# A change to a kernel

A Trainium2 kernel in Tile. Each change is traced through the code before it is run; then its result is given, and at the end why.

## The inputs

The reference program's inputs, by name, type and shape:

~~~text
x: float32 [32, 512, 64]
adj: float32 [512, 512]
L0_gnn_weight_self: float32 [64, 64]
L0_gnn_weight_neighbor: float32 [64, 64]
L0_gnn_bias: float32 [64]
L1_gnn_net_params: float32 [8192]
L2_gnn_W: float32 [64, 64]
L2_gnn_a: float32 [128]
L3_gnn_Wh: float32 [8, 64, 128]
L3_gnn_bh: float32 [8, 128]
L3_gnn_W_out: float32 [1024, 64]
L3_gnn_b_out: float32 [64]
~~~

## The kernel

This version passes the check below. Parts that the changes do not touch are left out, as marked.

~~~python
from contextlib import ExitStack
import concourse.bass as bass
import concourse.tile as tile
from concourse import mybir
from concourse.masks import make_identity
from concourse._compat import with_exitstack
F32 = mybir.dt.float32
AF = mybir.ActivationFunctionType
OP = mybir.AluOpType
AX = mybir.AxisListType
PSUM = bass.MemoryType.PSUM
P = 128
# ... lines 13 to 17 left out
def fast_form(
    ctx: ExitStack,
# ... lines 20 to 34 left out
):
    nc = tc.nc
    B, N, F = x.shape
    C = N // P
    H, _, D = w_heads.shape
    G = min(8, B)
    NG = B // G
    F2 = 2 * F
    Q = P // 32
    const = ctx.enter_context(tc.tile_pool(name="const", bufs=1))
    xpool = ctx.enter_context(tc.tile_pool(name="xpool", bufs=1))
    tiny = ctx.enter_context(tc.tile_pool(name="tiny", bufs=4))
# ... lines 47 to 52 left out
    early = ctx.enter_context(tc.tile_pool(name="early", bufs=1))
    setup_ctx = ExitStack()
    setup = setup_ctx.enter_context(tc.tile_pool(name="setup", bufs=1))
# ... lines 56 to 58 left out
    def load_x(g, k, step):
        nc.sync.dma_start(
            xs[g][:, k : k + step],
            x[g * G + k : g * G + k + step].rearrange("b (p c) f -> p b c f", c=C),
# ... lines 63 to 66 left out
    def load_blockdiag(src, name):
        t = setup.tile([P, F2], F32, name=name)
# ... lines 69 to 86 left out
    wh_sb = const.tile([P, H, D], F32, name="wh_sb")
# ... lines 88 to 96 left out
    wo_sb = const.tile([P, H, F], F32, name="wo_sb")
    nc.sync.dma_start(wo_sb, w_out.rearrange("(h d) f -> d h f", d=D))
    bh_raw = setup.tile([H, D], F32, name="bh_raw")
    nc.gpsimd.dma_start(bh_raw, b_heads)
    wgv = setup.tile([P, F + 1], F32, name="wgv")
    bh = const.tile([P, H], F32, name="bh")
    m2 = const.tile([P, H, F], F32, name="m2")
    bh01 = const.tile([P, H], F32, name="bh01")
    wa1 = setup.tile([P, P], F32, name="wa1")
    adj_t_ctx = ExitStack()
    adj_t_pool = adj_t_ctx.enter_context(tc.tile_pool(name="adjt", bufs=1))
# ... lines 108 to 110 left out
    BC = B * C
# ... lines 112 to 114 left out
    least_out = const.tile([P, B // 2], F32, name="least_out")
# ... lines 116 to 120 left out
    def scales():
# ... lines 122 to 145 left out
        nc.scalar.copy(urow, ps)
# ... lines 147 to 164 left out
    def halves(k):
        return slice(k * F, (k + 1) * F)
    def row_pair(name):
        return pairs_of[0].tile([P, 2, N], F32, name=name, tag="row")
    acc_of, pairs_of = [], []
    def acc(name, shape):
        return acc_of[0].tile(shape, F32, name=name, tag=acc_of[1])
# ... lines 172 to 178 left out
    def order_adj():
        for c in range(C):
            (nc.vector.tensor_copy if c % 2 == 0 else nc.scalar.copy)(
                adj_p[:, c], adj_raw[:, c].rearrange("p (q k) -> p k q", k=C)
            )
    def transpose_adj(ps):
        for k in range(C):
# ... lines 186 to 188 left out
            nc.scalar.copy(adj_t[:, k, :], pt)
    def gat_weights():
        pw = acc("wgT_ps", [P, F2])
        nc.tensor.transpose(pw, wg2, ident)
        for k in range(2):
            nc.scalar.copy(wgv[halves(k), :F], pw[halves(k), halves(k)])
# ... lines 195 to 197 left out
        nc.scalar.copy(wa, pa)
# ... lines 199 to 201 left out
        nc.vector.scalar_tensor_tensor(size, wa, -1.0, wa, op0=OP.mult, op1=OP.max)
        pz = acc("size_ps", [P, 2])
        nc.tensor.matmul(pz, lhsT=wa1, rhs=size, start=True, stop=True)
        nc.vector.tensor_scalar(
            sound[:, :2], pz, 2 * E_MAX, None, op0=OP.is_le
        )
        nc.vector.tensor_scalar(wa1, wa1, wa[:, 0:1], None, op0=OP.mult)
    def flow_weights():
        whT = pairs_of[0].tile([P, H, 2, F], F32, name="whT", tag="row")
        pt = acc("whT_ps", [P, H, F])
        for h in range(H):
            nc.tensor.transpose(pt[:, h], wh_sb[:F, h, :], ident[:F, :F])
        for k in range(2):
            nc.scalar.copy(whT[:, :, k], pt)
        pm = acc("m2_ps", [P, H, F])
        for h in range(H):
            nc.tensor.matmul(
                pm[:, h],
                lhsT=whT[:, h].rearrange("p k f -> p (k f)"),
                rhs=whT[:, h, 0],
                start=True,
                stop=True,
            )
        nc.scalar.copy(m2, pm)
        pb = acc("bh_ps", [P, H])
        nc.tensor.transpose(pb, bh_raw, ident[:H, :H])
        nc.scalar.copy(bh, pb)
        nc.scalar.mul(bh01, pb, 0.01)
        nc.vector.tensor_reduce(
            least[:, BC : BC + 1], m2.rearrange("p h f -> p (h f)"), AX.X, OP.min,
            apply_absolute_value=True,
        )
    def pair_transpose(ps_pool, sb_tile, h, tag, evac, ps_tag="ps"):
        pt = ps_pool.tile([P, N], F32, name=f"{tag}_ps", tag=ps_tag)
        for c in range(C):
            nc.tensor.transpose(pt[:, c * P : (c + 1) * P], h[:, c], ident)
# ... lines 238 to 244 stand in the diff
        nc.gpsimd.memset(t, 0.0)
    ones = const.tile([P, 32], F32, name="ones32")
    nc.gpsimd.memset(ones, 1.0)
    class Pair:
        def begin(self):
            self.p = {}
            self.top = tops[0]
            tops.append(tops.pop(0))
        def features(self, step):
            pass
        def make_hx(self):
            pass
# ... lines 257 to 262 stand in the diff
        def y_pe(self):
            pass
        def y_act(self):
            pass
        def y_dve(self):
            pass
        def back(self):
            pass
        def back_dve(self):
            pass
        def back_pool(self):
            pass
        def store(self):
            pass
        def scores(self, r):
            g, x = self.terms()
            ps = ps_s.tile([P, 2, N], F32, name="s_ps", tag="s")
            self.s_ps[r] = ps
            for k in range(2):
                nc.tensor.matmul(
                    ps[:, k], lhsT=g[halves(k), r * P : (r + 1) * P], rhs=x[halves(k), :],
                    start=True, stop=True,
                )
        def maxima(self, r):
            if r == 0:
                self.begin()
            ps = self.s_ps.pop(r)
            self.p[r] = pbuf.tile([P, 2, N], F32, name="p_att")
            for k in range(2):
                at = k * C + r
                nc.vector.tensor_tensor_reduce(
                    out=self.p[r][:, k], in0=ps[:, k], in1=flow_neg[:, r], scale=-1.0,
                    scalar=BIG, op0=OP.add, op1=OP.min, accum_out=self.top[:, at : at + 1],
                )
        def spread_out(self):
            t = tiny.tile([P, 32], F32, name="top_t")
# ... lines 299 to 319 left out
        def values(self, j):
            if j == 0:
                self.av = ps_v.tile([P, N], F32, name="av")
            for k in range(2):
                nc.tensor.matmul(
                    self.av[halves(k), :],
# ... lines 326 to 329 left out
        def totals(self):
# ... lines 331 to 339 left out
            nc.scalar.copy(self.tot, ps)
        def totals_out(self):
            self.parts = tiny.tile([P, 2, 8], F32, name="parts")
            rows = self.tot.rearrange("(k e r) n -> k e r n", k=2, e=2)
            for e, queue in enumerate((nc.sync, nc.scalar)):
                queue.dma_start(
                    self.parts[:, e], rows[:, e, 0].rearrange("k (g i) -> k g i", i=8)
                )
        def recips(self):
            self.rec = tiny.tile([P, 8], F32, name="rec_flow")
            nc.vector.tensor_reduce(
                self.rec, self.parts.rearrange("p e i -> p i e"), AX.X, OP.add
            )
            nc.vector.reciprocal(self.rec, self.rec)
        def recips_out(self):
            self.rec_row = dram.tile([2, N], F32, name="rec_row")
            nc.sync.dma_start(
                self.rec_row.rearrange("k (g i) -> (k g) i", i=8), self.rec
            )
        def recips_in(self):
            self.recb = wk.tile([P, N], F32, name="recb")
            for k in range(2):
                nc.sync.dma_start(
                    self.recb[halves(k), :], self.rec_row[k : k + 1, :].to_broadcast([F, N])
                )
        def normalize(self):
            self.o = wk.tile([P, N], F32, name="o_att")
            nc.vector.tensor_tensor(self.o, self.av, self.recb, OP.mult)
    class Heads(Pair):
        hn = {}
        hs = {}
        hd = {}
        hx = {}
        cat = {}
        def __init__(self, b, i):
            self.b, self.i = b, i
            self.s_ps = {}
        def features(self, step):
            b = self.b
            if self.i:
                return
            mean, rstd = (t[:, b % 2] for t in flow_stats[b // 2])
# ... lines 382 to 388 stand in the diff
                        scale=1.0,
                    )
            elif step == 1:
                h = Heads.hn[b]
                for c in range(C):
                    nc.scalar.mul(h[:, c], h[:, c], rstd[:, c : c + 1])
            elif step == 2:
                h = Heads.hn[b]
                hs = Heads.hs[b] = early.tile([P, C, 2, F], F32, name="hs3", bufs=2)
                for c in range(C):
# ... lines 399 to 405 stand in the diff
                    least[:, b * C : (b + 1) * C], Heads.hn[b], AX.X, OP.max
                )
# ... lines 408 to 426 stand in the diff
                        "p h f -> p (h f)"
                    ),
                    rhs=u.x[halves(k), :],
                    start=True,
                    stop=True,
                )
            for k in range(2):
                u = self.pair[k]
                u.g = early.tile([P, N], F32, name="g", bufs=3)
                nc.scalar.copy(u.g, pss[k])
        def y_pe(self):
            self.y = []
            for k in range(2):
                ps = ps_m.tile([P, N], F32, name="y_ps", tag="m")
                nc.tensor.matmul(
                    ps, lhsT=wh_sb[halves(k), 2 * self.i + k, :], rhs=self.o[halves(k), :],
                    start=True, stop=True,
                )
                self.y.append(ps)
        def y_act(self):
            self.cat = row_pair("cat")
            for k in range(2):
                h = 2 * self.i + k
                nc.scalar.activation(
                    self.cat[:, k], self.y[k], AF.Identity, bias=bh01[:, h : h + 1], scale=0.01
                )
                Heads.cat[self.b, h] = self.cat[:, k]
        def y_dve(self):
            for k in range(2):
                h = 2 * self.i + k
                nc.vector.scalar_tensor_tensor(
                    self.cat[:, k], self.y[k], bh[:, h : h + 1], self.cat[:, k],
                    op0=OP.add, op1=OP.max,
                )
        def terms(self):
            return self.g, self.x
        def v(self, k, j):
            return self.hnv[:, j, :]
        def less_next(self, k, j):
            return self.hdv[:, j // 2]
    class Out(Pair):
# ... lines 468 to 483 stand in the diff
        def make_v(self):
            ps = ps_m.tile([P, C, P], F32, name="gV_ps", tag="m")
            for c in range(C):
                nc.tensor.transpose(ps[:, c], self.gT[:, c * P : (c + 1) * P], ident)
            self.gV = wk.tile([P, C, P], F32, name="gV", bufs=1)
            nc.scalar.copy(self.gV, ps)
            self.gD = wk.tile([P, C // 2, P], F32, name="gD", bufs=1)
            nc.vector.tensor_tensor(
                self.gD, ps[:, 0::2], self.gV[:, 1::2], OP.subtract
            )
# ... lines 494 to 499 stand in the diff
            )
        def terms(self):
            return self.gs, self.gs
        def v(self, k, j):
            return self.gV[:, j, halves(k)]
        def less_next(self, k, j):
            return self.gD[:, j // 2, halves(k)]
        def y_act(self):
            nc.scalar.activation(self.o, self.o, AF.Identity, bias=b_out2, scale=1.0)
        def back(self):
            self.ps = ps_m.tile([P, C, 2, F], F32, name="back_ps", tag="m")
            for c in range(C):
                nc.tensor.transpose(self.ps[:, c], self.o[:, c * P : (c + 1) * P], ident)
            y = row_pair("y")
            self.y, self.w = (
                y[:, k].rearrange("p (c k f) -> p c k f", k=2, c=C) for k in range(2)
            )
            nc.scalar.activation(self.w, self.ps, AF.Copy, bias=-1.0, scale=0.01)
        def back_dve(self):
            nc.vector.scalar_tensor_tensor(
                self.y, self.ps, -1.0, self.w, op0=OP.add, op1=OP.max
            )
        def back_pool(self):
            for k in range(2):
                nc.gpsimd.tensor_tensor(
                    self.y[:, :, k], self.y[:, :, k],
                    xs[self.b // G][:, self.b % G + k], OP.add,
                )
        def store(self):
            for k in range(2):
                nc.sync.dma_start(
                    out[self.b + k].rearrange("(p c) f -> p c f", c=C), self.y[:, :, k]
                )
    def any_zero():
        def across(src, rows, name):
            ps = ps_m.tile([P, P], F32, name=name, tag="m")
            n = src.shape[0]
            nc.tensor.transpose(ps[:rows, :n], src, ident[:n, :n])
            return ps[:rows, :n]
        own = tiny.tile([P, 1], F32, name="own")
        nc.vector.tensor_reduce(own, least, AX.X, OP.min)
        two = tiny.tile([1, 2], F32, name="two")
        nc.vector.tensor_reduce(two[:, 0:1], across(own, 1, "own_ps"), AX.X, OP.min)
        best = tiny.tile([B // 2, 2], F32, name="best")
        nc.vector.tensor_reduce(
            best,
            across(least_out, B // 2, "out_ps").rearrange("b (k f) -> b k f", k=2),
            AX.X, OP.max,
        )
        worst = tiny.tile([B // 2, 1], F32, name="worst")
        nc.vector.tensor_reduce(worst, best, AX.X, OP.min)
        nc.vector.tensor_reduce(
            two[:, 1:2], across(worst, 1, "worst_ps"), AX.X, OP.min
        )
        flag = tiny.tile([1, 1], F32, name="flag")
        nc.vector.tensor_reduce(flag, two, AX.X, OP.min)
        nc.vector.scalar_tensor_tensor(
            again, flag, 0.0, unsound, op0=OP.is_equal, op1=OP.max
        )
    def planned(units, products):
        class Nothing:
            def __getattr__(self, name):
                return lambda *args: None
        nothing = Nothing()
        def period(t):
            def unit(lag):
                return units[t - lag] if 0 <= t - lag < len(units) else nothing
            now, ahead = unit(0), unit(-1)
            for r in range(2, C):
                now.scores(r)
            unit(3).recips_in()
            unit(4).y_pe()
# ... lines 572 to 579 stand in the diff
            for r in range(2, C):
                now.maxima(r)
            now.spread_out()
            now.spread_in()
            for r in range(2):
                ahead.scores(r)
            unit(4).y_dve()
# ... lines 587 to 618 stand in the diff
    flow = []
# ... lines 620 to 639 stand in the diff
    flow_stats = [None] * (B // 2)
    with (
        tc.tile_pool(name="pairs_a", bufs=H + 3) as pairs,
        tc.tile_pool(name="ln_a", bufs=3) as lnp,
        tc.tile_pool(name="h_a", bufs=6) as hap,
        tc.tile_pool(name="work_a", bufs=2) as work,
        tc.tile_pool(name="ps_a", bufs=4, space=PSUM) as ps_t,
        tc.tile_pool(name="ps_o", bufs=2, space=PSUM) as ps_o,
        tc.tile_pool(name="ps_g", bufs=2, space=PSUM) as ps_g,
    ):
        M = B // 2
        def pair_of(i):
            b = 2 * i
            return xs[b // G][:, b % G : b % G + 2]
        def centre(to, i):
            x4 = pair_of(i)
            mean = tiny.tile([P, 2, C], F32, name="mean", bufs=B // 2 + 12)
            nc.vector.tensor_reduce(mean, x4, AX.X, OP.add)
            nc.vector.tensor_scalar(mean, mean, 1.0 / F, None, op0=OP.mult)
            nc.vector.tensor_tensor(
                to, x4, mean[:, :, :, None].to_broadcast([P, 2, C, F]), OP.subtract
            )
            return mean
        class Norm:
            def __init__(self, i):
                self.i = i
            def a(self):
                self.h = hap.tile([P, C, 2, F], F32, name="hn")
                self.hv = self.h.rearrange("p c k f -> p k c f")
                centre(self.hv, self.i)
            def square(self):
                self.sq = lnp.tile([P, 2, C, F], F32, name="sq")
                nc.scalar.activation(self.sq, self.hv, AF.Square)
            def relu(self):
                for k in range(2):
                    nc.vector.scalar_tensor_tensor(
                        self.hv[:, k], self.hv[:, k], 0.0,
                        self.rstd[:, k, :, None].to_broadcast([P, C, F]),
                        op0=OP.max, op1=OP.mult,
                    )
        class Spread:
            def __init__(self):
                self.var = tiny.tile([P, 4, 2, C], F32, name="var")
                self.norms = []
            def add(self, n):
                nc.vector.tensor_reduce(self.var[:, len(self.norms)], n.sq, AX.X, OP.add)
                self.norms.append(n)
            def root(self):
                self.m = len(self.norms)
                if self.m:
                    self.std = tiny.tile([P, 4, 2, C], F32, name="std")
                    nc.scalar.activation(
                        self.std[:, : self.m], self.var[:, : self.m], AF.Sqrt,
                        bias=eps, scale=1.0 / F,
                    )
            def turn(self):
                if self.m:
                    rstd = tiny.tile([P, 4, 2, C], F32, name="rstd", bufs=B // 2 + 9)
                    nc.vector.reciprocal(rstd[:, : self.m], self.std[:, : self.m])
                    for j, n in enumerate(self.norms):
                        n.rstd = rstd[:, j]
        def neighbours(lhs):
            p = ps_t.tile([P, N], F32, name="nt_ps", tag="ps")
            for k in range(C):
                nc.tensor.matmul(
                    p, lhsT=lhs(k), rhs=adj_t[:, k, :], start=(k == 0), stop=(k == C - 1)
# ... lines 706 to 717 stand in the diff
            for c in range(C):
                for i, (t, w) in enumerate(terms):
                    nc.tensor.matmul(
                        p[:, c],
                        lhsT=t[:, c * P : (c + 1) * P],
                        rhs=w,
                        start=(i == 0),
                        stop=(i == len(terms) - 1),
                    )
            return p
        class Gat:
            def __init__(self, i, h):
                self.i, self.h = i, h
            def flip(self):
                self.ht = flipped(self.h, "ht2")
            def prepare(self):
                self.wh_ps = [
                    ps_t.tile([P, C, F + 1], F32, name="wh_ps", tag="ps") for b in range(2)
                ]
                for b in range(2 * C):
                    for k in range(2):
                        nc.tensor.matmul(
                            self.wh_ps[b // C][halves(k), b % C],
                            lhsT=self.ht[halves(k), b * F : (b + 1) * F],
                            rhs=wgv[halves(k), :], start=True, stop=True,
                        )
                e1 = ps_t.tile([P, N], F32, name="e1_ps", tag="ps")
                for k in range(2):
                    nc.tensor.matmul(
                        e1[halves(k), :], lhsT=wa1[halves(k), :F], rhs=self.ht[halves(k), :],
                        start=True, stop=True,
                    )
                self.v = work.tile([P, 2 * C, F + 1], F32, name="v")
                self.q = tiny.tile([P, 2 * C], F32, name="q")
                for b in range(2):
                    e2 = self.wh_ps[b][:, :, F]
# ... lines 754 to 765 left out
            def scores(self, part):
                self.s = getattr(self, "s", []) + [row_pair("s") for b in range(C // 2)]
# ... lines 768 to 772 left out
            def values(self, rows=range(C)):
# ... lines 774 to 777 left out
                for r in rows:
                    for b in range(2 * C):
                        for k in range(2):
                            nc.tensor.matmul(
                                self.acc[k][:, r],
                                lhsT=self.s[b // 2][halves(k), b % 2, r * P : (r + 1) * P],
                                rhs=self.v[halves(k), b],
# ... lines 785 to 789 left out
            def read(self):
                rec = tiny.tile([P, 2, C], F32, name="rec")
                self.sq = o = work.tile([P, 2, C, F], F32, name="o")
# ... lines 793 to 798 left out
            def rest(self):
                o = self.sq
                e = row_pair("e")[:, 0].rearrange("p (k c f) -> p k c f", k=2, c=C)
                nc.scalar.activation(e, o, AF.Exp)
                x4 = pair_of(self.i)
                nc.vector.scalar_tensor_tensor(x4, o, 0.0, x4, op0=OP.max, op1=OP.add)
                nc.vector.scalar_tensor_tensor(x4, e, 1.0, x4, op0=OP.min, op1=OP.add)
                self.mean = centre(o, self.i)
                nc.scalar.activation(o, o, AF.Square)
                ended.append(self)
        n0, n1, n2, gat = {}, {}, {}, {}
        ended = []
        nt1b, z, po0 = {}, {}, {}
        def make(store, i):
            if 0 <= i < M:
                store[i] = Norm(i)
                return store[i]
        acc_of[:] = ps_t, "ps"
        pairs_of[:] = [pairs]
        def start():
            n = make(n0, 0)
            n.a()
            n.square()
            s = Spread()
            s.add(n)
            s.root()
            s.turn()
            n.relu()
            order_adj()
            transpose_adj(ps_t)
        def ends(i):
            po = project([(nt1b.pop(i), wl2[1])], "po1b")
            x4 = pair_of(i)
            for k in range(2):
                nc.vector.scalar_tensor_tensor(
                    x4[:, k], po[:, :, k, :], 0.0, x4[:, k], op0=OP.max, op1=OP.add
# ... lines 835 to 841 stand in the diff
            l0, l1 = 0 <= k < M, 0 <= k - 2 < M
            if l0:
                x2 = pair_of(k).rearrange("p k c f -> p (k c) f")
                nc.gpsimd.tensor_tensor(
                    x2, x2, bias0_b[:, None, :].to_broadcast([P, 2 * C, F]), OP.add
                )
            if k - 3 in nt1b:
                nt1b[k - 3] = copied(nt1b[k - 3], "nt1b")
            if k - 1 in po0:
                x4 = pair_of(k - 1)
                nc.vector.tensor_tensor(
                    x4, x4, po0.pop(k - 1).rearrange("p c k f -> p k c f"), OP.add
                )
            some = []
            n = make(n1, k - 1)
            if n:
                n.a()
                n.square()
                some.append(n)
            if l1:
                h = n1.pop(k - 2).h
                nt1 = copied(neighbours(lambda c: h[:, c]), "nt1")
            if k - 4 in n2:
                gat[k - 4] = Gat(k - 4, n2.pop(k - 4).h)
                gat[k - 4].flip()
            u = gat.pop(k - 5, None)
            if u:
                u.scores(0)
            if k - 3 in nt1b:
                ends(k - 3)
            if l0:
                h0 = n0.pop(k).h
                ht0 = flipped(h0, "ht0")
            n = make(n2, k - 3)
            if n:
                n.a()
                n.square()
                some.append(n)
# ... lines 880 to 888 left out
            if n:
                n.a()
                n.square()
                some.append(n)
# ... lines 893 to 910 left out
            if l1:
                nt1b[k - 2] = neighbours(lambda c: z[:, c, :])
# ... lines 913 to 916 left out
        def fill(n):
            p = ps_t.tile([P, N], F32, name="fill_ps", tag="ps")
            for i in range(n):
                nc.tensor.matmul(p, lhsT=ident, rhs=adj_t[:, 0, :], start=True, stop=True)
        def drain():
            g2, g1, g0 = gat.pop(M - 4), Gat(M - 3, n2.pop(M - 3).h), None
            nt1b[M - 2] = copied(nt1b[M - 2], "nt1b")
            h = n1.pop(M - 1).h
# ... lines 925 to 934 left out
            nt1b[M - 1] = neighbours(lambda c: z[:, c, :])
            s = Spread()
            s.add(n)
            u = ended.pop()
            s.add(u)
            s.root()
            nt1b[M - 1] = copied(nt1b[M - 1], "nt1b")
            g2.values(range(C // 2))
            g1.weigh()
            s.turn()
            n.relu()
            flow_stats[u.i] = u.mean, u.rstd
            g0 = Gat(M - 2, n2.pop(M - 2).h)
            ends(M - 1)
            n = make(n2, M - 1)
            n.a()
            n.square()
            g2.values(range(C // 2, C))
            g1.scores(0)
            g0.flip()
            g2.read()
            g1.scores(1)
            g0.prepare()
            fill(3)
            s = Spread()
            s.add(n)
            s.root()
            g1.values()
            s.turn()
            n.relu()
            last = Gat(M - 1, n2.pop(M - 1).h)
            last.flip()
            g0.weigh()
            g2.rest()
            g0.scores(0)
            g1.read()
            last.prepare()
            g0.scores(1)
            fill(6)
            g0.values()
            last.weigh()
            g1.rest()
# ... lines 977 to 983 stand in the diff
            fill(3)
            last.values()
            g0.rest()
            s.add(g1)
            last.read()
            last.rest()
            fill(6)
            s.add(g0)
            s.add(last)
            s.root()
            s.turn()
            for n in (g2, g1, g0, last):
                flow_stats[n.i] = n.mean, n.rstd
        mask_t = [
            setup.tile([P, C, N], F32, name=f"mask{b}", tag=("raw", "mask")[b])
            for b in range(2)
        ]
        def edges():
            for b in range(2):
                for k in range(2):
                    blocks = mask_t[b][:, k::2]
                    nc.vector.tensor_scalar(
                        blocks[halves(k)], adj_t[halves(k), b * C // 2 : (b + 1) * C // 2],
                        0.0, None, op0=OP.is_gt,
                    )
                    nc.sync.dma_start(blocks[halves(1 - k)], blocks[halves(k)])
        with tc.manual_schedule(
            engines={
                mybir.EngineType.PE,
                mybir.EngineType.DVE,
                mybir.EngineType.Activation,
            }
        ):
            start()
            begun = {
                0: gat_weights,
                1: edges,
                2: masks,
                3: flow_weights,
                4: scales,
            }
            for c in range(C):
                begun[6 + 2 * c] = lambda c=c: judge_rows(c)
            begun[7 + 2 * C] = judge
            for k in range(M + 1):
                slot(k, begun.get(k))
# ... lines 1030 to 1036 stand in the diff
        tc.tile_pool(name="dram", bufs=4, space=bass.MemoryType.DRAM)
    )
    ps_s = ctx.enter_context(tc.tile_pool(name="ps_s", bufs=2, space=PSUM))
    ps_m = ctx.enter_context(tc.tile_pool(name="ps_m", bufs=2, space=PSUM))
    ps_g = ctx.enter_context(tc.tile_pool(name="ps_g", bufs=1, space=PSUM))
    ps_v = ctx.enter_context(tc.tile_pool(name="ps_v", bufs=1, space=PSUM))
    acc_of[:] = ps_m, "m"
    with tc.manual_schedule(
        engines={
            mybir.EngineType.PE,
            mybir.EngineType.DVE,
            mybir.EngineType.Activation,
            mybir.EngineType.Pool,
            mybir.EngineType.SP,
        }
    ):
        for k in range(-1, len(flow) + ROOM):
            flow_period(k)
@with_exitstack
def general_form(
    ctx: ExitStack,
    tc: tile.TileContext,
    x: bass.AP,
    adj: bass.AP,
    w_self: bass.AP,
    w_nbr: bass.AP,
    bias0: bass.AP,
    net_params: bass.AP,
    w_gat: bass.AP,
    a_gat: bass.AP,
    w_heads: bass.AP,
    b_heads: bass.AP,
    w_out: bass.AP,
    b_out: bass.AP,
    out: bass.AP,
):
    nc = tc.nc
    B, N, F = x.shape
    C = N // P
    H, _, D = w_heads.shape
    G = min(8, B)
    NG = B // G
    F2 = 2 * F
    const = ctx.enter_context(tc.tile_pool(name="const", bufs=1))
    xpool = ctx.enter_context(tc.tile_pool(name="xpool", bufs=1))
    tiny = ctx.enter_context(tc.tile_pool(name="tiny", bufs=4))
    adj_p = const.tile([P, C, C, P], F32, name="adj_p")
    setup_ctx = ExitStack()
    setup = setup_ctx.enter_context(tc.tile_pool(name="setup", bufs=1))
# ... lines 1086 to 1088 left out
    for g in range(NG):
# ... lines 1090 to 1092 left out
        xs.append(xg)
    def load_blockdiag(src, name):
        t = const.tile([P, F2], F32, name=name)
# ... lines 1096 to 1115 left out
    wh_sb = const.tile([P, H, D], F32, name="wh_sb")
# ... lines 1117 to 1121 left out
    wo_sb = const.tile([P, H, F], F32, name="wo_sb")
    nc.gpsimd.dma_start(wo_sb, w_out.rearrange("(h d) f -> d h f", d=D))
    bh_raw = setup.tile([H, D], F32, name="bh_raw")
# ... lines 1125 to 1134 left out
    wgT2 = const.tile([P, F2], F32, name="wgT2")
    bh = const.tile([P, H], F32, name="bh")
    adj_t_ctx = ExitStack()
    adj_t_pool = adj_t_ctx.enter_context(tc.tile_pool(name="adjt", bufs=1))
    adj_t = adj_t_pool.tile([P, C, N], F32, name="adj_t")
    with tc.tile_pool(name="ps_setup", bufs=2, space=PSUM) as ps:
# ... lines 1141 to 1149 left out
        nc.tensor.transpose(pb[:, :H], bh_raw, ident[:H, :H])
        nc.vector.tensor_copy(bh, pb[:, :H])
# ... lines 1152 to 1170 left out
    def norm(pool, g, j, st):
        mean, rstd = st
        h = pool.tile([P, C, 2, F], F32, name="hn")
# ... lines 1174 to 1193 left out
    with (
        tc.tile_pool(name="ln_a", bufs=2) as lnp,
        tc.tile_pool(name="h_a", bufs=G // 2 + 2) as hap,
        tc.tile_pool(name="work_a", bufs=3) as wk,
        tc.tile_pool(name="ps_a", bufs=4, space=PSUM) as ps_t,
        tc.tile_pool(name="ps_o", bufs=4, space=PSUM) as ps_o,
    ):
        def neighbours(lhs, tag):
            p = ps_t.tile([P, N], F32, name=f"{tag}_ps", tag="ps")
# ... lines 1203 to 1207 left out
            nc.scalar.copy(t, p)
            return t
        def project(terms, tag):
            p = ps_o.tile([P, C, 2, F], F32, name=tag, tag="po")
            for c in range(C):
                for i, (t, w) in enumerate(terms):
# ... lines 1214 to 1221 left out
        for g in range(NG):
# ... lines 1223 to 1231 left out
            for j, h in enumerate(hs):
                ht = pair_transpose(ps_t, wk, h, "ht0", nc.vector.tensor_copy)
# ... lines 1234 to 1240 left out
            for j in range(G // 2):
                h = norm(hap, g, j, st)
                nt = neighbours(lambda k: h[:, k], "nt1")
                for i, w in enumerate(wl2):
                    po = project([(nt, w)], f"po1_{i}")
                    if i < len(wl2) - 1:
                        z = wk.tile([P, C, F2], F32, name="z")
# ... lines 1248 to 1254 left out
            gat_stats.append(stats(lnp, g))
    adj_t_ctx.close()
    setup_ctx.close()
    soft = ctx.enter_context(tc.tile_pool(name="soft", bufs=2))
    wk = ctx.enter_context(tc.tile_pool(name="work_b", bufs=2))
    ps_s = ctx.enter_context(tc.tile_pool(name="ps_s", bufs=2, space=PSUM))
    ps_t = ctx.enter_context(tc.tile_pool(name="ps_t", bufs=2, space=PSUM))
    ps_v = ctx.enter_context(tc.tile_pool(name="ps_v", bufs=2, space=PSUM))
    ps_p = ctx.enter_context(tc.tile_pool(name="ps_p", bufs=2, space=PSUM))
    cap_ctx = ExitStack()
    cap_pool = cap_ctx.enter_context(tc.tile_pool(name="cap", bufs=1))
# ... lines 1266 to 1272 left out
    class Unit:
# ... lines 1274 to 1295 left out
        def transpose(self, j):
            if j == 0:
                self.pt = soft.tile([P, C, N], F32, name="pt_att")
            ps = ps_t.tile([P, N], F32, name="pt_ps")
# ... lines 1300 to 1303 left out
            nc.scalar.copy(self.pt[:, j, :], ps)
# ... lines 1305 to 1338 left out
    class Gat(Unit):
        pair = {}
        def __init__(self, b):
            self.b = b
        def prep(self):
            b = self.b
            k = b % 2
            if k == 0:
# ... lines 1347 to 1352 left out
                pv = ps_p.tile([P, C, F2], F32, name="wh_ps", tag="ps")
# ... lines 1354 to 1358 left out
                wh = wk.tile([P, C, F2], F32, name="wh2")
                nc.scalar.copy(wh, pv)
# ... lines 1361 to 1368 left out
                Gat.pair = {"wht": wht, "wh": wh, "e1": e1}
            q = Gat.pair
# ... lines 1371 to 1375 left out
            nc.scalar.copy(self.e2, pe2)
# ... lines 1377 to 1397 left out
    class Head(Unit):
        wide = True
        cat = {}
        hx = {}
        def __init__(self, b, h):
            self.b, self.h = b, h
        def prep(self):
            b, h = self.b, self.h
            k = b % 2
            if h == 0:
                if k == 0:
                    hn = norm(wk, b // G, (b % G) // 2, flow_stats[b // G])
                    Head.hx[b // 2] = pair_transpose(
                        ps_p, wk, hn, "hx", nc.vector.tensor_copy
                    )
                Head.cat[b] = []
            rows = slice(k * F, (k + 1) * F)
            hx = Head.hx[b // 2][rows, :]
            w = wh_sb[rows, h, :]
            pt = ps_p.tile([P, N], F32, name="hT_ps", tag="ps")
            nc.tensor.matmul(pt, lhsT=w, rhs=hx, start=True, stop=True)
# ... lines 1419 to 1421 left out
            for c in range(C):
                nc.tensor.matmul(
                    pv[:, c], lhsT=hx[:, c * P : (c + 1) * P], rhs=w, start=True, stop=True
                )
            self.hV = wk.tile([P, C, D], F32, name="hV", bufs=4)
            nc.scalar.copy(self.hV, pv)
# ... lines 1428 to 1433 left out
        def end(self):
            o = wk.tile([P, N], F32, name="o_att")
            nc.scalar.activation(o, self.av, AF.Identity, bias=bh[:, self.h : self.h + 1])
            cat = wk.tile([P, N], F32, name="cat", bufs=H + 5)
            nc.vector.scalar_tensor_tensor(cat, o, 0.01, o, op0=OP.mult, op1=OP.max)
            Head.cat[self.b].append(cat)
    class Out(Unit):
        def __init__(self, b):
            self.b = b
        def prep(self):
            cat = Head.cat[self.b]
            pt = ps_p.tile([F, N], F32, name="g_ps", tag="ps")
            for h in range(H):
                nc.tensor.matmul(
                    pt, lhsT=wo_sb[:, h, :], rhs=cat[h], start=(h == 0), stop=(h == H - 1)
                )
            self.gT = wk.tile([F, N], F32, name="gT")
            nc.vector.tensor_copy(self.gT, pt)
            pv = ps_p.tile([P, C, F], F32, name="gV_ps", tag="ps")
            for c in range(C):
                nc.tensor.transpose(pv[:, c], self.gT[:, c * P : (c + 1) * P], ident[:F, :F])
            self.gV = wk.tile([P, C, F], F32, name="gV")
            nc.scalar.copy(self.gV, pv)
        def front(self, r):
            if r == 0:
                self.begin()
            flow_rows(self, r, self.gT[:, r * P : (r + 1) * P], self.gT)
        def v(self, j):
            return self.gV[:, j, :]
        def end(self):
            o = wk.tile([P, C, F], F32, name="o_out")
            nc.vector.tensor_tensor(
                o, self.av, b_out_b[:, None, :].to_broadcast([P, C, F]), OP.add
            )
            nc.vector.scalar_tensor_tensor(o, o, 0.01, o, op0=OP.mult, op1=OP.max)
            xb = xs[self.b // G][:, self.b % G]
            nc.vector.tensor_tensor(xb, xb, o, OP.add)
            nc.sync.dma_start(out[self.b].rearrange("(p c) f -> p c f", c=C), xb)
    LAG = 3
    def run(units):
        units = units + [None] * 3
        units[0].prep()
        for k in range(len(units) * C):
# ... lines 1477 to 1481 left out
            for back, step in ((C + LAG, "transpose"), (C + LAG + 1, "values")):
                if k >= back:
                    u, j = divmod(k - back, C)
                    if units[u]:
                        getattr(units[u], step)(j)
            if r == 1 and i + 1 < len(units) and units[i + 1]:
                units[i + 1].prep()
    run([Gat(b) for b in range(B)])
    cap_ctx.close()
    with tc.tile_pool(name="ln_c", bufs=1) as lnp:
        flow_stats = [stats(lnp, g) for g in range(NG)]
    order = []
    for b in range(B):
        for h in range(H):
            order.append(Head(b, h))
            if h == 2 and b > 0:
                order.append(Out(b - 1))
    order += [None, None, None, Out(B - 1)]
    run(order)
def gnn_stack_kernel(tc: tile.TileContext, *args: bass.AP):
    nc = tc.nc
    with tc.tile_pool(name="flag", bufs=1) as pool:
# ... lines 1504 to 1514 left out
def kernel(**inputs):
# ... lines 1516 to 1522 left out
    for name in _INS:
        a = _np.ascontiguousarray(inputs[name])
        arrays[f"in_{name}_dram"] = a
        args.append(
            nc.dram_tensor(
# ... lines 1528 to 1531 left out
    args.append(nc.dram_tensor("out_0_dram", shape, _mybir.dt.float32, kind="ExternalOutput").ap())
# ... lines 1533 to 1536 left out
~~~

## The check

Each version is built for the chip and then run in the instruction-level simulator with its race detector on. The run must end, and the outputs must be finite and agree with the reference within bounds. A version can fail by a data race, a semaphore race, a deadlock, NaN or inf, wrong values, a read of memory that it has not written, or a refusal by the build. The simulator fills memory that was never written with NaN and refuses most reads of bytes that still belong to an earlier tile. Tile gives a tile its slot at its first write; tiles of one tag take their slots in the order in which the code first writes them, while other ready work may be reordered; a deadlock over slots is found when the kernel is built.

## Change 1, to the kernel above

~~~diff
--- before.py
+++ after.py
@@ -238,7 +238,7 @@
         t = sb_tile(tag)
         evac(t, pt)
         return t
-    LATE = 6
+    LATE = 7
     ROOM = 6
     tops = [const.tile([P, 32], F32, name=f"top{i}") for i in range(2)]
     for t in tops:
@@ -257,6 +257,8 @@
         def make_g(self):
             pass
         def make_gs(self):
+            pass
+        def judge_product(self):
             pass
         def make_v(self):
             pass
@@ -382,7 +384,7 @@
             if step == 0:
                 less = tiny.tile([P, C], F32, name="less")
                 nc.scalar.mul(less, mean, -1.0)
-                h = Heads.hn[b] = early.tile([P, C, F], F32, name="hn3", bufs=3)
+                h = Heads.hn[b] = early.tile([P, C, F], F32, name="hn3", bufs=5)
                 for c in range(C):
                     nc.scalar.activation(
                         h[:, c], xs[b // G][:, b % G, c], AF.Relu, bias=less[:, c : c + 1],
@@ -399,7 +401,7 @@
                     nc.scalar.mul(
                         hs[:, c], h[:, c, None].to_broadcast([P, 2, F]), root_d[:, c : c + 1]
                     )
-                d = Heads.hd[b] = early.tile([P, C // 2, F], F32, name="hd3", bufs=3)
+                d = Heads.hd[b] = early.tile([P, C // 2, F], F32, name="hd3", bufs=5)
                 nc.gpsimd.tensor_tensor(d, h[:, 0::2], h[:, 1::2], OP.subtract)
             else:
                 nc.vector.tensor_reduce(
@@ -408,19 +410,18 @@
         def make_hx(self):
             if self.i == 0:
                 Heads.hx[self.b] = pair_transpose(
-                    acc_of[0], lambda n: early.tile([P, N], F32, name=n, bufs=2),
+                    acc_of[0], lambda n: early.tile([P, N], F32, name=n, bufs=4),
                     Heads.hs.pop(self.b), "hx", nc.scalar.copy, acc_of[1],
                 )
         def make_g(self):
-            if self.i % 2:
+            if self.b % 2:
                 return
-            b = self.b
             pss = [acc("g_ps", [P, N]) for k in range(2)]
             for k in range(2):
                 u = self.pair[k]
-                u.x = Heads.hx[b]
-                u.hnv = Heads.hn[b]
-                u.hdv = Heads.hd[b]
+                u.x = Heads.hx[u.b]
+                u.hnv = Heads.hn[u.b]
+                u.hdv = Heads.hd[u.b]
                 nc.tensor.matmul(
                     pss[k],
                     lhsT=m2[halves(k), 2 * u.i : 2 * u.i + 2, :].rearrange(
@@ -468,16 +469,15 @@
         def __init__(self, b):
             self.b = b
             self.s_ps = {}
-        def product(self, i):
-            if i == 0:
+        def product(self, h):
+            if h == 0:
                 self.gps = ps_g.tile([P, N], F32, name="gT_ps")
-            for h in range(2 * i, 2 * i + 2):
-                for k in range(2):
-                    nc.tensor.matmul(
-                        self.gps[halves(k), :], lhsT=wo_sb[:, h, :],
-                        rhs=Heads.cat.pop((self.b + k, h)),
-                        start=(h == 0), stop=(h == H - 1),
-                    )
+            for k in range(2):
+                nc.tensor.matmul(
+                    self.gps[halves(k), :], lhsT=wo_sb[:, h, :],
+                    rhs=Heads.cat.pop((self.b + k, h)),
+                    start=(h == 0), stop=(h == H - 1),
+                )
         def keep_product(self):
             self.gT = wk.tile([P, N], F32, name="gT", bufs=LATE + 1)
             nc.scalar.copy(self.gT, self.gps)
@@ -494,6 +494,7 @@
         def make_gs(self):
             self.gs = wk.tile([P, N], F32, name="gs")
             nc.gpsimd.tensor_tensor(self.gs, self.gT, urow, OP.mult)
+        def judge_product(self):
             nc.vector.tensor_reduce(
                 least_out[:, self.b // 2 : self.b // 2 + 1], self.gT, AX.X, OP.min,
                 apply_absolute_value=True,
@@ -572,8 +573,8 @@
             unit(1).shift(0)
             unit(1).exps(0)
             unit(4).y_act()
-            u, i = products.get(t - 1, (None, 0))
-            if u and i == H // 2 - 1:
+            u, h = products.get(t - 1, (None, 0))
+            if u and h == H - 1:
                 u.keep_product()
             unit(1).shift(2)
             unit(1).exps(2)
@@ -587,32 +588,36 @@
             unit(3).normalize()
             for r in range(2):
                 ahead.maxima(r)
-            unit(-3).features(3)
             unit(4).back()
-            unit(5).back_pool()
-            unit(-2).make_gs()
             unit(2).totals()
             unit(2).totals_out()
             unit(1).shift(1)
             unit(1).exps(1)
-            u, i = products.get(t, (None, 0))
+            u, h = products.get(t, (None, 0))
             if u:
-                u.product(i)
+                u.product(h)
             for j in range(C):
                 unit(2).values(j)
             unit(1).join(1)
             unit(1).shift(3)
             unit(1).exps(3)
+            unit(5).back_pool()
+            unit(-2).make_gs()
             unit(2).recips()
             unit(2).recips_out()
             unit(5).store()
             unit(4).back_dve()
             unit(1).join(3)
+            unit(-3).features(3)
+            unit(-2).judge_product()
             unit(1).make_v()
-            unit(-3).make_hx()
+            unit(-4).make_hx()
             unit(-2).make_g()
             for step in range(3):
-                unit(step - 6).features(step)
+                for lag, odd in ((step - 7, 0), (step - 11, 1)):
+                    u = unit(lag)
+                    if getattr(u, "i", None) == 0 and u.b % 2 == odd:
+                        u.features(step)
             if t == len(units):
                 any_zero()
         return period
@@ -620,20 +625,21 @@
     due = []
     products = {}
     late = []
-    for b in range(B):
-        heads = [Heads(b, i) for i in range(H // 2)]
-        if b % 2 == 0:
-            out_unit = Out(b)
-        for i, u in enumerate(heads):
-            u.pair = heads[i // 2 * 2 : i // 2 * 2 + 2]
-            flow.append(u)
-            if b % 2:
-                products[len(flow) + 3] = out_unit, i
-            if due and len(flow) >= due[0][0]:
-                v = due.pop(0)[1]
-                (flow if v.b < B - 2 - 2 * LATE else late).append(v)
-        if b % 2 == 1:
-            due.append((len(flow) + LATE, out_unit))
+    for b in range(0, B, 2):
+        out_unit = Out(b)
+        for i in range(H // 2):
+            pair = [Heads(b + k, i) for k in range(2)]
+            for k in range(2):
+                u = pair[k]
+                u.pair = pair
+                flow.append(u)
+                if k:
+                    for e in range(2):
+                        products[len(flow) + 3 + e] = out_unit, 2 * i + e
+                if due and len(flow) >= due[0][0]:
+                    v = due.pop(0)[1]
+                    (flow if v.b < B - 2 - 2 * LATE else late).append(v)
+        due.append((len(flow) + LATE, out_unit))
     flow += late + [due.pop()[1]]
     assert not due and len(late) == LATE
     flow_period = planned(flow, products)
@@ -706,12 +712,13 @@
                 )
             return p
         def copied(p, tag):
-            t = work.tile([P, N], F32, name=tag)
+            t = work.tile([P, N], F32, name=tag, bufs=1 + (tag == "nt1b"))
             nc.scalar.copy(t, p)
             return t
         def flipped(h, tag):
             return pair_transpose(
-                ps_t, lambda n: work.tile([P, N], F32, name=n), h, tag, nc.scalar.copy
+                ps_t, lambda n: work.tile([P, N], F32, name=n, bufs=1), h, tag,
+                nc.scalar.copy,
             )
         def project(terms, tag):
             p = ps_o.tile([P, C, 2, F], F32, name=tag, tag="po")
@@ -835,7 +842,7 @@
                 )
         def middle(nt1):
             po = project([(nt1, wl2[0])], "po1a")
-            z = work.tile([P, C, F2], F32, name="z")
+            z = work.tile([P, C, F2], F32, name="z", bufs=1)
             nc.scalar.activation(z, po.rearrange("p c b f -> p c (b f)"), AF.Relu)
             return z
         def slot(k, more):
@@ -977,7 +984,7 @@
             last.scores(0)
             s = Spread()
             s.add(g2)
-            for i in range(-6, -1):
+            for i in range(-10, -1):
                 flow_period(i)
             g0.read()
             last.scores(1)
@@ -1030,7 +1037,7 @@
             drain()
     adj_t_ctx.close()
     setup_ctx.close()
-    pairs_of[:] = [ctx.enter_context(tc.tile_pool(name="pairs_b", bufs=H - 1))]
+    pairs_of[:] = [ctx.enter_context(tc.tile_pool(name="pairs_b", bufs=H - 2))]
     pbuf = ctx.enter_context(tc.tile_pool(name="pbuf", bufs=4 * C - 2))
     wk = ctx.enter_context(tc.tile_pool(name="work_b", bufs=2))
     dram = ctx.enter_context(
~~~

### Trace

1. Hunks in order.
 - `LATE` 6→7 (insertion point of each Out, `gT` slots).
 - `Pair.judge_product` stub.
 - `early` tags: `hn3` 3→5, `hd3` 3→5, `hx` 2→4.
 - `make_g` pairs two batches instead of two `i`.
 - `product` takes one head per call.
 - `judge_product` is split from `make_gs`.
 - `planned`: `keep_product` test, moved `features(3)`, `back_pool`, `make_gs`; `make_hx` at lag -4; features at lags `step-7` (even b) and `step-11` (odd b).
 - Flow order and `products` are rebuilt.
 - `work` tags other than `nt1b` in `copied`, the `flipped` tags and `z` go to 1 slot.
 - Drain runs periods from -10.
 - `pairs_b` H-1→H-2.

2. Shapes. `whT_ps` `[P, H, F]` with rows of F=64 must fit a bank, so H≤8. The old assertion `not due` with LATE=6 needs at least 6 heads per pair, and the old slices of two `i` need H//2 even: H=8. The work uses C=4, N=512.

3. Flow list. The first pair takes 0..7 in the order (i=0,b0),(i=0,b1),... and is due at 8+7=15. The second pair takes 8..14, Out 0 is index 15, and (i=3,b1) is 16. In general, if E is the last head of a pair, its Out is E+8 and is popped at the 7th head of the next pair. Late are v.b from B-16 to B-4, seven of them, for B≥16; the remaining due entry is the last Out, at E+8 as well. `assert not due and len(late) == LATE` holds.

4. Do product periods collide? A b1 unit at n gives `products[n+4]` and `[n+5]`. First pair: n=1,3,5,7 gives 5..12. Second pair: n=9,11,13,16 gives 13..18, then 20,21. The third pair starts at 17, with b1 at 18: 22,23. There is no collision. `ps_g` has one slot: `keep_product` for key 12 runs in period 13, before `u.product(h)` with h=0 of that period. Closed.

5. Are both cats written before `product`? In period n+4, `unit(4).y_act()` and `unit(4).y_dve()` precede it, and the b0 cat is older. Heads 2i and 2i+1 are the two rows of one cat tile, so the second call reads the same tiles. The `start=(h == 0)` matmuls write partitions 0-63 and 64-127, different quadrants; the Trainium skill's PSUM page clears bits only on quadrants written, so neither half loses its sum.

6. `row` slots, now 6. Cats for n-1 and n live until period n+5; the next b0 cat is allocated in n+5 before that product. That is 3, or 4 when two units follow, plus a `y` tile from `back` at o+4 until its store at o+5. In the late tail the `y` tiles follow each other with about 2 or 3 live. Six suffice.

7. `gT`: product 7 is in E+5, kept in E+6; `make_gs` for E+8 is in period E+6, later in that period. `judge_product` follows. The tail holds 7 late plus the last, 8 = LATE+1, and the earlier Out has passed `make_v`. `least_out` is complete before `any_zero`.

8. Features. Let even b start at n. Odd b runs at n-10, n-9, n-8; even b at n-7, n-6, n-5. `make_hx` is at n-4 and n-3, each after its `hs3`. `make_g` on b0 is at n-2, after both `hx`. For `Nothing`, `getattr(u,"i",None)` is a lambda, not 0; for Out it is None. Each step therefore occurs once per batch.

9. `hn3` slots. Is 5 enough when no Out separates pairs? Pairs start at n, n+8, n+16. The odd tile of the third is written in n+6; the first pair's two are still read by `values` in n+8 and n+9, the second pair has two: total 5. The third's even tile is written in n+9, after that period's `values` loop, with even b of the first pair already free. The mixed case n, n+9, n+17 writes at n+7 and n+10, where `values` of index n+8 falls in n+10 before the features: 5 again at most. `hd3` is written later and is easier. The exact limit of the build's slot order is met by program order, so no cycle follows.

10. `hx`, 4 slots: the next pair's are written at n+4 and n+5 while two are live; the third pair's at n+12, after the first pair's last scores at n+7 or n+8. `hs3`: odd n-8, even n-5, read n-4 and n-3, 2 slots suffice.

11. `g`, 3 slots, two per `make_g`. Normal: at period m-1 only g(m) is still needed, since `now.scores` of m-1 came first. With Out between b0 (m+1) and b1 (m+3), the next `make_g` is in m+2, where only g(m+3) is live: 1+2=3. `make_g` operands keep K=64 and M=128, and `hs` doubles its feature rows, so `u.x[halves(k), :]` exists for either k.

12. PSUM tag `m`, 2 slots: `y_ps` pair is drained by `y_act`/`y_dve`, `back_ps` by `back_dve`, then `gV_ps`, `hx_ps`, and two `g_ps`, each with its evacuation issued before the next need. The moved `back_pool` still precedes `store`, and it writes `y` after the prior period's `back_dve`. `make_gs` reuses a `gs` slot whose last `now.scores` is already issued. What `join` runs on is left out, but the moved calls depend only on earlier calls.

13. Drain periods -10..-2. Period -10 does batch 1, -7 batch 0. Period -2 also starts batch 3 (index 9) and needs `flow_stats[1]`; only the last four pairs lack statistics there, and M≥8, so it is set. `make_hx` in -4 and -3 and `make_g` in -2 use `ps_t`. The main loop resumes at -1, so no period is missing.

14. Single slots in `work`. `z` is read by `neighbours` in its own slot; `nt1` feeds `middle`. `ht2` is read in the printed `prepare`; in the drain `g0.prepare()` precedes `last.flip()`. The calls in slot lines 880 to 910 are left out; nothing printed keeps a second one alive. `nt1b` keeps 2.

15. Space. `early` grows 2x1024+2x512+2x2048 = 7168 B. `work` loses `nt0`, `nt1`, `ht0`, `ht2`, `z` at 2048 B each, 10240 B, so the first phase shrinks by 3072 B. The second phase grows 7168+2048-4096 = 5120 B, after `setup` and `adjt` are closed. Its total cannot be formed from printed lines, so a refusal for space stays possible.

16. Weighing. No printed access lacks a writer or a slot. The riskiest new access is the fifth `hn3` write at n+6, closed by `bufs=5` and by `values` standing before the features in each period. The remaining doubts are the 5 KiB in the second phase and the unprinted slot lines. The forecast is that the version passes.

Verdict before the run: it passes the check (chance of passing: 80 in 100).

### Result

The version passed the check. It also gave the right result on a Trainium2 chip.

## Why change 1 passed

A near version deadlocked:

~~~text
DeadlockException: Deadlock detected!
Tile hn3_4654 (needed by I-4655, InstActivation from kernel.py::389) is waiting for a slot of tag 'hn3' (without tag= or offset=, a tile's tag is its name) of pool 'early' (bufs=4); all of that tag's slots are held by hn3_3783, hn3_3801, hn3_3843, hn3_4114.
Tile tot_ps_4710 (needed by I-4711, InstMatmult from kernel.py::337) is waiting for a slot of tag 'm' of pool 'ps_m' (bufs=2); all of that tag's slots are held by y_ps_4668, y_ps_4670.
If the tiles on a line above must be live at the same time, raise bufs= for their tag or give some of them another tag.
  line 1539, in kernel: with _tile.TileContext(nc) as tc:
~~~

From that version to this one (the hunks that bear on the fault; 5 others are left out):

~~~diff
--- before.py
+++ after.py
@@ -385,5 +385,5 @@
                 less = tiny.tile([P, C], F32, name="less")
                 nc.scalar.mul(less, mean, -1.0)
-                h = Heads.hn[b] = early.tile([P, C, F], F32, name="hn3", bufs=4)
+                h = Heads.hn[b] = early.tile([P, C, F], F32, name="hn3", bufs=5)
                 for c in range(C):
                     nc.scalar.activation(
~~~

The place most easily broken is the `hn3` count. The odd batch is now normalised early: `(step - 7, 0), (step - 11, 1)` writes it in period s-10, where s is the pair's first flow index, and the even batch in s-7.

Pairs start at flow indices 0, 8 and 17. Period 7 writes batch 5 while batches 2 and 3 wait and `unit(2).values(j)` still owes reads of batch 0 (period 8) and batch 1 (period 9). That makes five live tiles, which `name="hn3", bufs=5` holds.

The near version had `bufs=4`. Its message fits this. The four holders are likely batches 1, 0, 3 and 2 in write order, and `hn3_4654` is batch 5.

The second line of the message closes the cycle. The wanted `hn3` is written by an Activation instruction, I-4655. The `y_act` that reads `y_ps_4668` and `y_ps_4670` likely stands behind it on that manually ordered engine, and `y_dve`, their last reader, needs the `cat` that `y_act` writes. `tot_ps_4710` needs one of those slots, and the PE `values` calls that would free an `hn3` follow `totals`.

The deciding rule comes from the message: a first write waits while all slots of its tag are held. The periods come from the code.

The trace in hindsight. The forecast was right. Step 9 decided it: it counts five live `hn3` tiles, and the near version with four confirms that count.

Step 6 is false in "or 4 when two units follow": the second product in n+5 frees the pair of cats before the cat of n+6, so 3 cats are live.

Step 7 is false in "The tail holds 7 late plus the last, 8". The last `gT` is written in E+6, after `make_v` of the Outs at E+1 to E+4, so 4 are live then; the peak is 7.

Step 12 leaves `tot_ps` out of its list for tag `m`; the message shows it there.

Step 14 rested on left-out slot lines, and step 15 on a total that could not be formed. The pass settles both for this build.

To carry over. When a software pipeline moves a producer to an earlier period, count live tiles at each first write, including the first, unevenly spaced groups, and check whether the reads that free a slot are issued behind that write through another engine's order.
